# A change to a kernel

A Trainium2 kernel in Tile for eight cores. Each change is traced through the code before it is run; then its result is given, and at the end why.

## The inputs

From the reference program:

~~~python
kernel_name = 'mk_macaron_d1_jaxref_r4_378460'
~~~

The reference program's inputs, by name, type and shape, before any split over the cores:

~~~text
L0_attn_x: bfloat16 [8, 1024, 256]
L0_attn_W_attn: bfloat16 [768, 256]
L0_attn_b_attn: bfloat16 [768]
L0_attn_W_proj: bfloat16 [256, 256]
L0_attn_b_proj: bfloat16 [256]
L0_attn_rel_emb: bfloat16 [32, 16]
L0_ffn_in_proj_w: bfloat16 [768, 256]
L0_ffn_in_proj_b: bfloat16 [768]
L0_ffn_out_proj_w: bfloat16 [256, 256]
L0_ffn_out_proj_b: bfloat16 [256]
L0_ffn_ln1_g: bfloat16 [256]
L0_ffn_ln1_b: bfloat16 [256]
L0_ffn_ln2_g: bfloat16 [256]
L0_ffn_ln2_b: bfloat16 [256]
L0_ffn_wg: bfloat16 [256, 8]
L0_ffn_w1: bfloat16 [8, 256, 1024]
L0_ffn_b1: bfloat16 [8, 1024]
L0_ffn_w2: bfloat16 [8, 1024, 256]
L0_ffn_b2: bfloat16 [8, 256]
~~~

## The kernel

This version passes the check below.

~~~python
import math
from contextlib import nullcontext
import ml_dtypes
import numpy as np
import concourse.bass as bass
import concourse.tile as tile
from concourse import mybir
F32 = mybir.dt.float32
BF = mybir.dt.bfloat16
ACT = mybir.ActivationFunctionType
ALU = mybir.AluOpType
AX = mybir.AxisListType
NCH = 8
LN_EPS = 1e-5
CAP = 1024.0
LIMIT = 72.0
def input_shard_spec():
    ax = ("core_a", "core_b", "hbm")
    return {
        "L0_ffn_w1": (ax, None, None),
        "L0_ffn_b1": (ax, None),
        "L0_ffn_w2": (ax, None, None),
        "L0_ffn_b2": (ax, None),
    }
def _bf_consts():
    p = np.arange(128)
    l, i = p // 16, p % 16
    ident = np.eye(128)
    m1 = (l[:, None] == l[None, :]) & (i[:, None] < i[None, :])
    sel = l[:, None] == np.arange(8)[None, :]
    l64 = np.arange(128) % 8
    rows = (np.arange(128) < 64)[:, None]
    la = (l64[:, None] == l[None, :]) & rows
    lb = (l64[:, None] < l[None, :]) & rows
    k = np.arange(256) % 32
    mask = np.where((p[:, None] % 32) // 8 == k[None, :] // 8, 0.0, -30000.0)
    bones = p[:, None] // 16 == np.arange(8)[None, :]
    return np.concatenate([ident, m1, sel, la, lb, ident[::-1], mask, bones], axis=1).astype(ml_dtypes.bfloat16)
def _lc_table():
    l = np.arange(128) // 16
    r = np.arange(64)
    out = np.zeros((8, 64, 128))
    for c in range(8):
        out[c] = ((r % 8)[:, None] == l[None, :]) & ((r // 8) < c)[:, None]
    return out.astype(ml_dtypes.bfloat16)
def _f_consts():
    return np.broadcast_to(np.arange(8.0), (128, 8)).astype(np.float32)
def _t5_consts():
    t = np.arange(384)
    delta = t - 127
    rp = np.maximum(delta, 0).astype(np.int32)
    with np.errstate(divide="ignore"):
        lg = np.log(rp.astype(np.float32) / np.float32(16) + np.float32(1e-10)).astype(np.float32)
    large = 16 + (lg / np.float32(math.log(8)) * np.float32(16)).astype(np.int32)
    large = np.minimum(large, 31)
    bucket = np.where(rp < 16, rp, large)
    oh = (bucket[None, :] == np.arange(32)[:, None]).astype(np.float32)
    valid = np.broadcast_to((delta >= 0).astype(np.float32), (32, 384))
    return np.concatenate([oh, valid], axis=1).astype(ml_dtypes.bfloat16)
def kernel(tc, ins, outs):
    nc = tc.nc
    out = outs[0]
    with (
        tc.tile_pool(name="const", bufs=1) as cst,
        tc.tile_pool(name="big", bufs=1) as big,
        tc.tile_pool(name="work", bufs=2) as wk,
        tc.tile_pool(name="small", bufs=2) as sm,
        tc.tile_pool(name="dram", bufs=1, space=bass.MemoryType.DRAM) as dram,
        tc.tile_pool(name="ps2", bufs=2, space=bass.MemoryType.PSUM) as ps2,
        tc.tile_pool(name="ps1", bufs=3, space=bass.MemoryType.PSUM) as ps1,
        tc.tile_pool(name="psa", bufs=1, space=bass.MemoryType.PSUM) as psa,
    ):
        _body(tc, nc, ins, out, cst, big, wk, sm, dram, ps2, ps1, psa)
def _body(tc, nc, ins, out, cst, big, wk, sm, dram, ps2, ps1, psa):
    pid = nc.partition_id()
    nc.scalar.preload_act_table_set("natural_log_exp_and_others")
    x = ins["L0_attn_x"]
    def mm(dtype=F32):
        if dtype == F32:
            return ps1.tile([128, 512], F32, tag="mm", name="mm")
        return ps1.tile([128, 1024], BF, tag="mm", name="mmb")
    def sc2(name):
        return ps2.tile([128, 2, 512], F32, tag="sc", name=name)
    xall = big.tile([128, NCH, 256], BF, name="xall", tag="xall")
    xv = x[:, :, :].rearrange("l (j c i) d -> l c i j d", j=8, c=8)
    for l in range(8):
        eng = nc.sync if l % 2 == 0 else nc.scalar
        eng.dma_start(
            out=xall[16 * l : 16 * l + 16, :, :],
            in_=xv[l, bass.ds(pid, 1), :, :, :].rearrange("o i j d -> (o i) j d"),
        )
    cb = cst.tile([128, 912], BF, name="cb")
    nc.sync.dma_start(out=cb[:], in_=nc.inline_tensor(_bf_consts(), name="cbt")[:, :])
    ident = cb[:, 0:128]
    m1 = cb[:, 128:256]
    sel = cb[:, 256:264]
    la = cb[0:64, 264:392]
    lb = cb[0:64, 392:520]
    flip = cb[:, 520:648]
    maskt = cb[:, 648:904]
    bones = cb[:, 904:912]
    hm = cst.tile([128, 8, 128], BF, name="hm")
    nc.gpsimd.tensor_copy(hm[:], bones.unsqueeze(2).to_broadcast([128, 8, 128]))
    wnat = big.tile([128, 16, 256], BF, name="wnat", tag="s8a")
    nc.scalar.dma_start(out=wnat[:, 0:6, :], in_=ins["L0_ffn_in_proj_w"][:, :].rearrange("(m p) d -> p m d", p=128))
    nc.sync.dma_start(out=wnat[:, 6:8, :], in_=ins["L0_ffn_out_proj_w"][:, :].rearrange("(m p) d -> p m d", p=128))
    w12 = big.tile([128, 4096], BF, name="w12", tag="s8b")
    w1n = w12[:, 0:2048].rearrange("p (k f) -> p k f", k=2)
    w2n = w12[:, 2048:4096].rearrange("p (m d) -> p m d", m=8)
    nc.sync.dma_start(out=w1n, in_=ins["L0_ffn_w1"][0, :, :].rearrange("(k p) f -> p k f", p=128))
    nc.sync.dma_start(out=w2n, in_=ins["L0_ffn_w2"][0, :, :].rearrange("(m p) d -> p m d", p=128))
    iota8 = cst.tile([128, 8], F32, name="iota8")
    nc.sync.dma_start(out=iota8[:], in_=nc.inline_tensor(_f_consts(), name="cft")[:, :])
    lc = cst.tile([64, 128], BF, name="lc")
    lct = nc.inline_tensor(_lc_table(), name="lct")
    nc.sync.dma_start(out=lc[:], in_=lct[bass.ds(pid, 1), :, :].rearrange("o p f -> (o p) f"))
    nc.sync.dma_start(out=wnat[:, 8:14, :], in_=ins["L0_attn_W_attn"][:, :].rearrange("(m p) d -> p m d", p=128))
    nc.sync.dma_start(out=wnat[:, 14:16, :], in_=ins["L0_attn_W_proj"][:, :].rearrange("(m p) d -> p m d", p=128))
    t5 = cst.tile([32, 768], BF, name="t5")
    nc.sync.dma_start(out=t5[:], in_=nc.inline_tensor(_t5_consts(), name="t5t")[:, :])
    def colvec(ap, m, name):
        raw = cst.tile([128, m], BF, name=name + "_b")
        with nc.allow_non_contiguous_dma("bias vector"):
            nc.gpsimd.dma_start(out=raw[:], in_=ap.rearrange("(m p) -> p m", p=128))
        return raw
    def rowbc(ap, name, n=128):
        raw = cst.tile([n, 256], BF, name=name)
        nc.gpsimd.dma_start(out=raw[:], in_=ap.rearrange("(o d) -> o d", o=1).to_broadcast([n, 256]))
        return raw
    ipb_b = colvec(ins["L0_ffn_in_proj_b"][:], 6, "ipb")
    obbr = rowbc(ins["L0_ffn_out_proj_b"][:], "obbr", 1)
    g1_b = colvec(ins["L0_ffn_ln1_g"][:], 2, "g1")
    b1ln_c = colvec(ins["L0_ffn_ln1_b"][:], 2, "b1ln")
    wg_b = cst.tile([128, 2, 8], BF, name="wg_b")
    nc.gpsimd.dma_start(out=wg_b[:], in_=ins["L0_ffn_wg"][:, :].rearrange("(k p) e -> p k e", p=128))
    fb1_b = colvec(ins["L0_ffn_b1"][0, :], 8, "fb1")
    fb2 = cst.tile([1, 256], BF, name="fb2")
    nc.gpsimd.dma_start(out=fb2[:], in_=ins["L0_ffn_b2"][:, :])
    g1bc = rowbc(ins["L0_ffn_ln1_g"][:], "g1bc")
    b1bc = rowbc(ins["L0_ffn_ln1_b"][:], "b1bc")
    g2bc = rowbc(ins["L0_ffn_ln2_g"][:], "g2bc")
    b2bc = rowbc(ins["L0_ffn_ln2_b"][:], "b2bc")
    abv_b = colvec(ins["L0_attn_b_attn"][512:768], 2, "abv")
    pbbc = rowbc(ins["L0_attn_b_proj"][:], "pbbc")
    emb = cst.tile([32, 16], BF, name="emb")
    nc.gpsimd.dma_start(out=emb[:], in_=ins["L0_attn_rel_emb"][:, :])
    embT = cst.tile([128, 32], BF, name="embT")
    onec = cst.tile([128, 1], BF, name="onec")
    nc.vector.memset(onec[:], 1.0)
    qb_b = cst.tile([128, 2], BF, name="qb_b")
    nc.gpsimd.memset(qb_b[:], 0.0)
    with nc.allow_non_contiguous_dma("bias vector"):
        for j in range(NCH):
            nc.sync.dma_start(out=embT[16 * j : 16 * j + 16, :], in_=ins["L0_attn_rel_emb"][:, :].rearrange("b h -> h b"))
        nc.gpsimd.dma_start(out=qb_b[:], in_=ins["L0_attn_b_attn"][0:256].rearrange("(g p) -> p g", p=128))
    ipb = cst.tile([128, 2], F32, name="ipb")
    g1c = cst.tile([128, 2], F32, name="g1c")
    qb = cst.tile([128, 2], F32, name="qb")
    g2h, b2h = g2bc, b2bc
    wgs = cst.tile([128, 2, 8], BF, name="wgs")
    nc.gpsimd.tensor_copy(ipb[:], ipb_b[:, 0:2])
    nc.gpsimd.tensor_copy(g1c[:], g1_b[:])
    for k in range(2):
        nc.gpsimd.tensor_scalar(wgs[:, k, :], wg_b[:, k, :], g1c[:, k : k + 1], None, ALU.mult)
    nc.gpsimd.tensor_copy(qb[:], qb_b[:])
    nc.gpsimd.tensor_scalar(g2h[:], g2bc[:], 0.5, None, ALU.mult)
    nc.gpsimd.tensor_scalar(b2h[:], b2bc[:], 0.5, None, ALU.mult)
    eps = cst.tile([128, 1], F32, name="eps")
    nc.vector.memset(eps[:], LN_EPS)
    ones = cst.tile([1, 128], BF, name="ones")
    nc.vector.memset(ones[:], 1.0)
    obr = cst.tile([1, 256], BF, name="obr")
    pbb = cst.tile([128, 256], F32, name="pbb")
    def ln_stats(src, mv, j):
        st = sm.tile([128, 6], F32, tag="bst", name="bst", bufs=4)
        nc.vector.bn_stats(st[:], src)
        nc.vector.bn_aggr(mv[:, j, :], st[:])
    def ln_rstd(mv, n, name, nmr=False):
        lnv = sm.tile([128, n], F32, tag="lnv%d" % n, name="lnv", bufs=3)
        rs = sm.tile([128, n], F32, tag="rs%s%d" % (name, n), name="rs", bufs=3)
        nc.scalar.activation(lnv[:], mv[:, 0:n, 1], ACT.Ln, bias=eps[:])
        nc.scalar.activation(rs[:], lnv[:], ACT.Exp, scale=-0.5)
        if not nmr:
            return rs
        nm = sm.tile([128, n], F32, tag="nm%s%d" % (name, n), name="nm", bufs=3)
        nc.vector.scalar_tensor_tensor(nm[:], mv[:, 0:n, 0], -1.0, rs[:], ALU.mult, ALU.mult)
        return rs, nm
    def evac(eng, dst, src):
        if eng == "v":
            nc.vector.tensor_copy(dst, src)
        else:
            nc.scalar.copy(dst, src)
    ipT = big.tile([128, 2, 768], BF, name="ipT")
    owT = big.tile([128, 2, 256], BF, name="owT")
    waqk = big.tile([128, 2, 2, 256], BF, name="waqk")
    waV = big.tile([128, 2, 256], BF, name="waV")
    wpT = big.tile([128, 2, 256], BF, name="wpT")
    w1T = big.tile([128, 8, 256], BF, name="w1T", tag="s4")
    def transpose_to(dst_list, src_list):
        pt = mm(BF)
        for n, s in enumerate(src_list):
            nc.tensor.transpose(pt[:, 128 * n : 128 * n + 128], s, ident)
        for eng, dst, a, b, rr in dst_list:
            src = pt[:, 128 * a : 128 * b]
            if rr:
                src = src.rearrange(rr[0], **rr[1])
            evac(eng, dst, src)
    def prep_inproj():
        for k in range(2):
            transpose_to(
                [("v" if k else "s", ipT[:, k, :], 0, 6, None)],
                [wnat[:, m, 128 * k : 128 * k + 128] for m in range(6)],
            )
    def prep_outproj():
        transpose_to(
            [("v", owT[:].rearrange("p k d -> p (k d)"), 0, 4, None)],
            [wnat[:, 6 + m, 128 * k : 128 * k + 128] for k in range(2) for m in range(2)],
        )
        ps = mm()
        for k in range(2):
            nc.tensor.matmul(ps[0:1, 0:256], lhsT=ipb_b[:, 4 + k : 5 + k], rhs=owT[:, k, :], start=(k == 0), stop=(k == 1))
        nc.vector.tensor_tensor(obr[:], ps[0:1, 0:256], obbr[:], ALU.add)
    G = [list(range(8))]
    payload = big.tile([128, 2, 256], BF, name="payload")
    brow = big.tile([1, 256], BF, name="brow")
    wall = big.tile([128, 8, 512], BF, name="wall")
    ball = big.tile([8, 256], BF, name="ball")
    cnts = [big.tile([8, 64], BF, name="cnt%d" % f) for f in range(2)]
    cntg = [big.tile([64, 64], BF, name="cntg%d" % f) for f in range(2)]
    xs = [big.tile([128, 2, 256], BF, name="xs%d" % j, tag="xs%d" % j) for j in range(4)]
    xr = [big.tile([128, 2, 256], BF, name="xr%d" % j) for j in range(4)]
    ysn = {}
    yr = [big.tile([128, 2, 256], BF, name="yr%d" % j) for j in range(4)]
    fing = [big.tile([128, 2, 8, 256], BF, name="fing%d" % j) for j in range(4)]
    wgb = cst.tile([128, 8], F32, name="wgb")
    def prep_gate():
        ps = mm()
        for k in range(2):
            nc.tensor.matmul(ps[:, 0:8], lhsT=b1ln_c[:, k : k + 1].to_broadcast([128, 128]), rhs=wg_b[:, k, :], start=(k == 0), stop=(k == 1))
        nc.vector.tensor_copy(wgb[:], ps[:, 0:8])
    def prep_expert(cc, sem):
        for q in range(2):
            transpose_to(
                [("s" if q else "v", w1T[:, 4 * q : 4 * q + 4, :].rearrange("p m d -> p (m d)"), 0, 8, None)],
                [w1n[:, k, 128 * (4 * q + m) : 128 * (4 * q + m) + 128] for m in range(4) for k in range(2)],
            )
            yield
        wraw = big.tile([128, 2, 256], BF, name="wraw", tag="ue")
        for db in range(2):
            ps = mm()
            for m in range(8):
                nc.tensor.matmul(ps[:, 0:256], lhsT=w1T[:, m, 128 * db : 128 * db + 128], rhs=w2n[:, m, :], start=(m == 0), stop=(m == 7))
            nc.vector.tensor_scalar(payload[:, db, :], ps[:, 0:256], g1c[:, db : db + 1], None, ALU.mult)
            nc.scalar.copy(wraw[:, db, :], ps[:, 0:256])
            yield
        ps = mm()
        for k in range(2):
            nc.tensor.matmul(ps[0:1, 0:256], lhsT=b1ln_c[:, k : k + 1], rhs=wraw[:, k, :], start=(k == 0), stop=False)
        for m in range(8):
            nc.tensor.matmul(ps[0:1, 0:256], lhsT=fb1_b[:, m : m + 1], rhs=w2n[:, m, :], start=False, stop=(m == 7))
        nc.vector.tensor_tensor(brow[:], ps[0:1, 0:256], fb2[:], ALU.add)
        cc.remote_dma_broadcast_einops(wall[:], payload[:].rearrange("p k d -> p (k d)"), remote_sem=sem, repeat="R p f -> S p R f")
        n = 16
        n += cc.remote_dma_broadcast_einops(ball[:], brow[:], remote_sem=sem, repeat="R p f -> S (R p) f")
        cc.wait_inc(sem, n, acquire=[wall[:], ball[:]])
        yield
    def prep_attn():
        transpose_to(
            [("s" if w else "v", waqk[:, w].rearrange("p k d -> p (k d)"), 4 * w, 4 * w + 4, None) for w in range(2)],
            [wnat[:, 8 + 2 * w + m, 128 * k : 128 * k + 128] for w in range(2) for k in range(2) for m in range(2)],
        )
        yield
        transpose_to(
            [("v", waV[:].rearrange("p k d -> p (k d)"), 0, 4, None), ("s", wpT[:].rearrange("p k d -> p (k d)"), 4, 8, None)],
            [wnat[:, 12 + 2 * w + m, 128 * k : 128 * k + 128] for w in range(2) for k in range(2) for m in range(2)],
        )
        yield
        ps = mm()
        for k in range(2):
            nc.tensor.matmul(ps[:, 0:256], lhsT=abv_b[:, k : k + 1].to_broadcast([128, 128]), rhs=wpT[:, k, :], start=(k == 0), stop=(k == 1))
        nc.vector.tensor_tensor(pbb[:], ps[:, 0:256], pbbc[:], ALU.add)
        yield
    etab = big.tile([128, 16, 256], BF, name="etab")
    def prep_t5():
        ps = mm()
        nc.tensor.matmul(ps[0:16, 0:384], lhsT=emb[:], rhs=t5[:, 0:384], start=True, stop=True)
        ne31 = sm.tile([16, 1], F32, tag="ne31", name="ne31")
        nc.vector.tensor_scalar(ne31[:], embT[0:16, 31:32], -1.0, None, ALU.mult)
        fe = wk.tile([16, 384], F32, tag="r", name="fe", bufs=3)
        nc.scalar.activation(fe[:], ps[0:16, 0:384], ACT.Exp, bias=ne31[:])
        fb = wk.tile([16, 384], BF, tag="pr", name="fb", bufs=3)
        nc.vector.tensor_tensor(fb[:], fe[:], t5[0:16, 384:768], ALU.mult)
        fd = dram.tile([16, 384], BF, name="fd")
        nc.sync.dma_start(out=fd[:], in_=fb[:])
        base = fd[:]
        src = bass.AP(tensor=base.tensor, offset=base.offset, ap=[[1, 128], [384, 16], [1, 256]])
        nc.sync.dma_start(out=etab[:], in_=src)
        safe_limit()
        yield
    class State:
        pass
    def ffn_state(f):
        S = State()
        S.f = f
        S.ps, S.last = {}, {}
        S.mT = {}
        S.ohd = dram.tile([8, 1024], BF, name="ohd%d" % f)
        S.y1r = big.tile([128, NCH, 256], BF, name="y1r", tag="y1r")
        S.y1T = big.tile([128, NCH, 2, 128], BF, name="y1T", tag="y1T")
        S.oh = big.tile([128, 8, 8], BF, name="oh", tag="oh")
        S.gv = big.tile([128, 8], F32, name="gv", tag="gv")
        S.lg = big.tile([128, 8, 8], F32, name="lg", tag="lg")
        S.idx = big.tile([128, 8, 8], mybir.dt.uint32, name="idx", tag="idx")
        S.mx = big.tile([128, 8, 8], F32, name="mx", tag="mx")
        S.ohT = big.tile([8, 1024], BF, name="ohT", tag="ohT")
        return S
    def ffn_a(S, p, xin, pre=None):
        js = [2 * p, 2 * p + 1]
        j0 = 2 * p
        hs = slice(j0, j0 + 2)
        def bank(name):
            return sc2(name)[:, 0, :] if S.f == 0 else mm()
        mv = sm.tile([128, 2, 2], F32, tag="mv0", name="mv0", bufs=3)
        for a, j in enumerate(js):
            if pre:
                pre(j)
            ln_stats(xin[j], mv, a)
        rs = ln_rstd(mv, 2, "0")
        yield
        xn = wk.tile([128, 2, 256], BF, tag="xn", name="xn", bufs=4)
        for a, j in enumerate(js):
            nc.vector.tensor_scalar(xn[:, a, :], xin[j], mv[:, a, 0:1], rs[:, a : a + 1], ALU.subtract, ALU.mult)
        pt = mm(BF)
        for a in range(2):
            for k in range(2):
                nc.tensor.transpose(pt[:, 256 * a + 128 * k : 256 * a + 128 * k + 128], xn[:, a, 128 * k : 128 * k + 128], ident)
        xnT = wk.tile([128, 2, 2, 128], BF, tag="xnT", name="xnT", bufs=3)
        nc.scalar.copy(
            xnT[:].rearrange("p a k (i l) -> p (a k) l i", l=8),
            pt[:, 0:512].rearrange("p (c l i) -> p c l i", l=8, i=16),
        )
        yield
        qk = wk.tile([128, 4, 256], BF, tag="qk", name="qk", bufs=3)
        for w in range(2):
            ps = mm()
            for m in range(2):
                for k in range(2):
                    nc.tensor.matmul(
                        ps[:, 256 * m : 256 * m + 256], lhsT=ipT[:, k, 256 * w + 128 * m : 256 * w + 128 * m + 128], rhs=xnT[:, :, k, :], start=(k == 0), stop=(k == 1)
                    )
            if w == 0:
                for m in range(2):
                    nc.scalar.activation(qk[:, m, :], ps[:, 256 * m : 256 * m + 256], ACT.Identity, bias=ipb[:, m : m + 1])
            else:
                nc.vector.tensor_copy(qk[:, 2:4, :].rearrange("p m t -> p (m t)"), ps[:])
        yield
        v = wk.tile([128, 2, 256], BF, tag="v", name="v", bufs=4)
        ps = mm()
        for a in range(2):
            for k in range(2):
                nc.tensor.matmul(ps[:, 256 * a : 256 * a + 256], lhsT=xnT[:, a, k, :], rhs=ipT[:, k, 512:768], start=(k == 0), stop=(k == 1))
        nc.scalar.copy(v[:].rearrange("p a d -> p (a d)"), ps[:])
        yield
        smax = sm.tile([128, 2, 4], F32, tag="smax", name="smax", bufs=3)
        s_sb = wk.tile([128, 2, 4, 32], F32, tag="s_sb", name="s_sb", bufs=3)
        for par in range(2):
            sc = bank("sc")
            nc.tensor.matmul(sc[:, 0:128], lhsT=ident, rhs=maskt[:, 0:128], start=True, stop=False, skip_group_check=True)
            for a in range(2):
                for hp in range(2):
                    for b in range(4):
                        c0 = 128 * a + 32 * b
                        nc.tensor.matmul(
                            sc[32 * b : 32 * b + 32, 64 * a + 32 * hp : 64 * a + 32 * hp + 32],
                            lhsT=qk[64 * par : 64 * par + 64, hp, c0 : c0 + 32],
                            rhs=qk[64 * par : 64 * par + 64, 2 + hp, c0 : c0 + 32],
                            start=False,
                            stop=True,
                            skip_group_check=True,
                        )
            scv = sc[:, 0:128].rearrange("p (g k) -> p g k", k=32)
            nc.vector.tensor_reduce(smax[:, par, :], scv, AX.X, ALU.max)
            nc.vector.tensor_tensor(s_sb[:, par], scv, smax[:, par, :].unsqueeze(2).to_broadcast([128, 4, 32]), ALU.subtract)
        yield
        pr = wk.tile([128, 8, 32], BF, tag="pr", name="pr", bufs=3)
        nc.scalar.activation(pr[:].rearrange("p g k -> p (g k)"), s_sb[:].rearrange("p r g k -> p (r g k)"), ACT.Exp, scale=0.125)
        ssum = sm.tile([128, 8], F32, tag="ssum", name="ssum", bufs=3)
        nc.vector.tensor_reduce(ssum[:], pr[:], AX.X, ALU.add)
        nc.vector.reciprocal(ssum[:], ssum[:])
        nc.vector.tensor_tensor(pr[:], pr[:], ssum[:].unsqueeze(2).to_broadcast([128, 8, 32]), ALU.mult)
        pT = wk.tile([128, 256], BF, tag="pT", name="pT", bufs=3)
        nc.vector.transpose(pT[:], pr[:].rearrange("p g k -> p (g k)"))
        yield
        oTs = wk.tile([128, 4, 128], BF, tag="oTs", name="oTs", bufs=3)
        for b in range(4):
            oT = bank("oT")
            for par in range(2):
                for a in range(2):
                    for hp in range(2):
                        h = 2 * hp + par
                        nc.tensor.matmul(
                            oT[64 * par : 64 * par + 64, 64 * a + 32 * hp : 64 * a + 32 * hp + 32],
                            lhsT=v[32 * b : 32 * b + 32, a, 64 * h : 64 * h + 64],
                            rhs=pT[32 * b : 32 * b + 32, 32 * (4 * par + 2 * a + hp) : 32 * (4 * par + 2 * a + hp) + 32],
                            start=True,
                            stop=True,
                            tile_position=(32 * b, 64 * par),
                        )
            src = oT[:, 0:128].rearrange("p (g i l) -> p g l i", g=4, i=4)
            dst = oTs[:].rearrange("p g (l i) -> p g l i", l=8)[:, :, :, 4 * b : 4 * b + 4]
            evac("v" if b % 2 else "s", dst, src)
            if b == 1:
                yield
        yield
        mv1 = sm.tile([128, 2, 2], F32, tag="mv1", name="mv1", bufs=3)
        if S.f == 0:
            r = wk.tile([128, 2, 256], F32, tag="r", name="r", bufs=3)
        rp = bank("r") if S.f == 0 else mm()[:]
        for a in range(2):
            ra = rp[:, 256 * a : 256 * a + 256]
            nc.tensor.matmul(ra, lhsT=ident, rhs=xn[:, a, :], start=True, stop=False)
            nc.tensor.matmul(ra, lhsT=ones[:], rhs=obr[:], start=False, stop=False)
            for hp in range(2):
                nc.tensor.matmul(ra, lhsT=oTs[:, 2 * a + hp, :], rhs=owT[:, hp, :], start=False, stop=(hp == 1))
        if S.f == 0:
            nc.scalar.copy(r[:].rearrange("p a d -> p (a d)"), rp)
        else:
            r = rp.rearrange("p (a d) -> p a d", a=2)
        for a in range(2):
            ln_stats(r[:, a, :], mv1, a)
        rs1 = ln_rstd(mv1, 2, "1")
        yield
        yn = wk.tile([128, 2, 256], BF, tag="v", name="yn", bufs=4)
        for a in range(2):
            nc.vector.tensor_scalar(yn[:, a, :], r[:, a, :], mv1[:, a, 0:1], rs1[:, a : a + 1], ALU.subtract, ALU.mult)
        pt = mm(BF)
        for a in range(2):
            for k in range(2):
                nc.tensor.transpose(pt[:, 256 * a + 128 * k : 256 * a + 128 * k + 128], yn[:, a, 128 * k : 128 * k + 128], ident)
        evac("v" if S.f else "s", S.y1T[:, hs].rearrange("p a k t -> p (a k t)"), pt[:, 0:512])
        yv = S.y1r[:, hs, :]
        nc.gpsimd.tensor_tensor(yv, yn[:], g1bc[:].unsqueeze(1).to_broadcast([128, 2, 256]), ALU.mult)
        nc.gpsimd.tensor_tensor(yv, yv, b1bc[:].unsqueeze(1).to_broadcast([128, 2, 256]), ALU.add)
        yield
        ps = mm()
        for a, j in enumerate(js):
            for k in range(2):
                nc.tensor.matmul(ps[:, 8 * a : 8 * a + 8], lhsT=S.y1T[:, j, k, :], rhs=wgs[:, k, :], start=(k == 0), stop=(k == 1))
        nc.vector.tensor_tensor(S.lg[:, hs, :], ps[:, 0:16].rearrange("p (a e) -> p a e", e=8), wgb[:].unsqueeze(1).to_broadcast([128, 2, 8]), ALU.add)
        for j in js:
            nc.vector.max_with_indices(S.mx[:, j, :], S.idx[:, j, :], S.lg[:, j, :])
        nc.vector.tensor_tensor(S.oh[:, hs, :], iota8[:].unsqueeze(1).to_broadcast([128, 2, 8]), S.idx[:, hs, 0:1].to_broadcast([128, 2, 8]), ALU.is_equal)
        pt = mm(BF)
        for a, j in enumerate(js):
            nc.tensor.transpose(pt[0:8, 128 * a : 128 * a + 128], S.oh[:, j, :], ident)
        nc.vector.tensor_copy(S.ohT[:, 128 * j0 : 128 * j0 + 256], pt[0:8, 0:256])
        if p < 3:
            nc.sync.dma_start(out=S.ohd[:, 128 * j0 : 128 * j0 + 256], in_=S.ohT[:, 128 * j0 : 128 * j0 + 256])
        dl = sm.tile([128, 2, 8], F32, tag="dl", name="dl")
        nc.vector.tensor_tensor(dl[:], S.lg[:, hs, :], S.mx[:, hs, 0:1].to_broadcast([128, 2, 8]), ALU.subtract)
        nc.scalar.activation(dl[:], dl[:], ACT.Exp)
        nc.vector.tensor_reduce(S.gv[:, hs], dl[:], AX.X, ALU.add)
        nc.vector.reciprocal(S.gv[:, hs], S.gv[:, hs])
        yield
    def counts_send(S, f, cc, cnt_sem):
        ps = mm()
        ohf = S.oh[:].rearrange("p j e -> p (j e)")
        nc.tensor.matmul(ps[0:8, 0:64], lhsT=sel, rhs=ohf, start=True, stop=True)
        nc.vector.tensor_copy(cnts[f][:], ps[0:8, 0:64])
        n = cc.remote_dma_broadcast_einops(cntg[f][:], cnts[f][:], remote_sem=cnt_sem, repeat="R p f -> S (R p) f")
        cc.wait_inc(cnt_sem, n, acquire=[cntg[f][:]])
    def counts_recv(S, f):
        ohf = S.oh[:].rearrange("p j e -> p (j e)")
        ps = mm()
        lo = ps[:, 0:64]
        cg = cntg[f]
        mms = [(m1, ohf, lo), (lc[:], cg[:], lo)]
        for s in range(1, 8):
            mms.append((la, cg[:, 0 : 64 - 8 * s], ps[:, 8 * s : 64]))
        for jp in range(8):
            mms.append((lb, cg[:, 8 * jp : 8 * jp + 8].unsqueeze(1).to_broadcast([64, 8, 8]), lo.rearrange("p (j e) -> p j e", e=8)))
        for n_, (l_, r_, o_) in enumerate(mms):
            nc.tensor.matmul(o_, lhsT=l_, rhs=r_, start=(n_ == 0), stop=(n_ == len(mms) - 1), skip_group_check=True)
        kp = sm.tile([128, 8, 8], F32, tag="kp", name="kp")
        nc.vector.scalar_tensor_tensor(kp[:], lo.rearrange("p (j e) -> p j e", e=8), CAP, S.oh[:], ALU.is_lt, ALU.mult)
        S.gk = big.tile([128, 8], F32, name="gk", tag="gk")
        nc.vector.tensor_reduce(S.gk[:], kp[:], AX.X, ALU.add)
        nc.vector.tensor_tensor(S.gk[:], S.gk[:], S.gv[:], ALU.mult)
    def ffn_moe(S, j):
        xm = wk.tile([128, 2, 8, 128], BF, tag="xm", name="xm", bufs=3)
        if j < 6:
            if j % 2 == 0:
                S.mT[j // 2] = mp = wk.tile([128, 8, 256], BF, tag="mT", name="mT")
                base = S.ohd[:]
                src = bass.AP(tensor=base.tensor, offset=base.offset + 128 * j, ap=[[0, 128], [1024, 8], [1, 256]])
                nc.sync.dma_start(out=mp[:], in_=src)
            mT = S.mT[j // 2][:, :, 128 * (j % 2) : 128 * (j % 2) + 128]
        else:
            if j == 6:
                S.mT[3] = wk.tile([128, 8, 256], BF, tag="mT", name="mT")
            mT = S.mT[3][:, :, 128 * (j - 6) : 128 * (j - 5)]
            for q in range(2):
                ps = mm()
                for e in range(4):
                    nc.tensor.matmul(ps[:, 128 * e : 128 * e + 128], lhsT=ident[0:8, 4 * q + e : 4 * q + e + 1].to_broadcast([8, 128]), rhs=S.ohT[:, 128 * j : 128 * j + 128], start=True, stop=True)
                nc.scalar.copy(mT[:, 4 * q : 4 * q + 4, :], ps[:].rearrange("p (e t) -> p e t", e=4))
        for k in range(2):
            nc.vector.tensor_tensor(xm[:, k, :, :], S.y1T[:, j, k, :].unsqueeze(1).to_broadcast([128, 8, 128]), mT, ALU.mult)
        yield
        if j % 2 == 0:
            S.bank = sc2("me")
        ps = S.bank[:, 0, 256 * (j % 2) : 256 * (j % 2) + 256]
        n = 0
        for e in range(8):
            for k in range(2):
                nc.tensor.matmul(ps[:, 0:256], lhsT=xm[:, k, e, :], rhs=wall[:, e, 256 * k : 256 * k + 256], start=(n == 0), stop=False)
                n += 1
        S.last[j] = nc.tensor.matmul(ps[:, 0:256], lhsT=S.ohT[:, 128 * j : 128 * j + 128], rhs=ball[:], start=False, stop=True)
        S.ps[j] = ps[:, 0:256]
        yield
    def ffn_b1(S, j, mv, a):
        r2 = wk.tile([128, 256], F32, tag="r2", name="r2", bufs=4)
        nc.vector.scalar_tensor_tensor(r2[:], S.ps[j], S.gk[:, j : j + 1], S.y1r[:, j, :], ALU.mult, ALU.add)
        ln_stats(r2[:], mv, a)
        return r2
    def ffn_b2(r2, mv, rs, a):
        z = wk.tile([128, 256], BF, tag="z", name="z")
        rs, nm = rs
        nc.scalar.activation(z[:], r2[:], ACT.Identity, bias=nm[:, a : a + 1], scale=rs[:, a : a + 1])
        nc.vector.tensor_tensor(z[:], z[:], g2h[:], ALU.mult)
        return z
    D = State()
    D.o, D.near, D.av, D.score = {}, {}, {}, {}
    nrm = cst.tile([128, 2, 128], BF, name="nrm")
    thr = cst.tile([128, 1], F32, name="thr")
    flag = cst.tile([128, 1], mybir.dt.int32, name="flag")
    def safe_limit():
        d = sm.tile([128, 32], F32, tag="emd", name="emd", bufs=1)
        rg = sm.tile([128, 2], F32, tag="emr", name="emr", bufs=1)
        nc.vector.tensor_tensor(d[:], embT[:], embT[:, 31:32].to_broadcast([128, 32]), ALU.subtract)
        nc.vector.tensor_reduce(rg[:, 0:1], d[:], AX.X, ALU.max)
        nc.vector.tensor_reduce(rg[:, 1:2], d[:], AX.X, ALU.min)
        nc.vector.scalar_tensor_tensor(rg[:, 0:1], rg[:, 1:2], -1.0, rg[:, 0:1], ALU.mult, ALU.max)
        nc.vector.tensor_scalar(rg[:, 0:1], rg[:, 0:1], -4.0, 4.0 * LIMIT, ALU.mult, ALU.add)
        nc.vector.tensor_scalar(rg[:, 0:1], rg[:, 0:1], 0.0, None, ALU.max)
        nc.vector.tensor_tensor(thr[:], rg[:, 0:1], rg[:, 0:1], ALU.mult)
    def safe_check():
        pt = mm(BF)
        for s in range(2):
            nc.tensor.transpose(pt[:, 128 * s : 128 * s + 128], nrm[:, s, :], ident)
        m2 = sm.tile([128, 2], F32, tag="m2", name="m2", bufs=1)
        nc.vector.tensor_reduce(m2[:], pt[:, 0:256].rearrange("p (s t) -> p s t", s=2), AX.X, ALU.max)
        nc.vector.tensor_tensor(m2[:, 0:1], m2[:, 0:1], m2[:, 1:2], ALU.mult)
        ok = sm.tile([128, 1], BF, tag="ok", name="ok", bufs=1)
        nc.vector.tensor_tensor(ok[:], m2[:, 0:1], thr[:], ALU.is_le)
        ps = mm()
        nc.tensor.matmul(ps[:, 0:1], lhsT=ok[:].to_broadcast([128, 128]), rhs=onec[:], start=True, stop=True)
        nc.vector.tensor_scalar(flag[:], ps[:, 0:1], 127.5, None, ALU.is_lt)
    def slow_attention(rv):
        kT, qT, vv, osl = D.kT, D.qT, D.vv, D.osl
        with tc.If(rv > 0):
            ps = mm()
            nc.tensor.matmul(ps[0:16, 0:384], lhsT=emb[:], rhs=t5[:, 0:384], start=True, stop=True)
            t1 = wk.tile([128, 1024], F32, tag="xm", name="sl1", bufs=3)
            fl, neg = t1[0:16, 0:384], t1[0:16, 384:768]
            nc.vector.tensor_scalar(fl, ps[0:16, 0:384], embT[0:16, 31:32], None, ALU.subtract)
            nc.vector.tensor_tensor(fl, fl, t5[0:16, 384:768], ALU.mult)
            nc.vector.tensor_scalar(neg, t5[0:16, 384:768], 1.0, 30000.0, ALU.subtract, ALU.mult)
            nc.vector.tensor_tensor(fl, fl, neg, ALU.add)
            fld = dram.tile([16, 384], F32, name="fld")
            nc.sync.dma_start(out=fld[:], in_=fl)
            ltd = dram.tile([16, 128, 256], F32, name="ltd")
            b = fld[:]
            src = bass.AP(tensor=b.tensor, offset=b.offset, ap=[[384, 16], [1, 128], [1, 256]])
            nc.sync.dma_start(out=ltd[:], in_=src)
            with tc.For_i(0, 2) as g:
                with tc.For_i(0, 8) as r:
                    lt = wk.tile([128, 1024], F32, tag="xm", name="lt", bufs=3)
                    nc.sync.dma_start(
                        out=lt[:, 0:256], in_=ltd[:].rearrange("(g r) p x -> g r p x", r=8)[bass.ds(g, 1), bass.ds(r, 1), :, :].rearrange("o q p x -> (o q p) x")
                    )
                    kq = wk.tile([128, 2, 8, 128], BF, tag="mT", name="slkq")
                    nc.vector.tensor_tensor(
                        kq[:, 0],
                        qT[:, bass.ds(g, 1), :].rearrange("p o (j t) -> p (o j) t", t=128),
                        hm[:, bass.ds(r, 1), :].to_broadcast([128, 8, 128]),
                        ALU.mult,
                    )
                    nc.vector.tensor_copy(kq[:, 1], kT[:, bass.ds(g, 1), :].rearrange("p o (j t) -> p (o j) t", t=128))
                    qg = kq[:, 0].rearrange("p a b -> p (a b)")
                    kg = kq[:, 1].rearrange("p a b -> p (a b)")
                    for j in range(NCH):
                        L = 128 * (j + 1)
                        sc = sc2("ssl")
                        scf = sc[:].rearrange("p a b -> p (a b)")
                        for c0 in range(0, L, 512):
                            c1 = min(L, c0 + 512)
                            nc.tensor.matmul(
                                scf[:, c0:c1],
                                lhsT=qg[:, 128 * j : 128 * j + 128],
                                rhs=kg[:, c0:c1],
                                start=True,
                                stop=True,
                            )
                        s = wk.tile([128, 1024], F32, tag="xm", name="sls", bufs=3)
                        for kb in range(j + 1):
                            w = slice(128 * kb, 128 * kb + 128)
                            if kb >= j - 1:
                                x0 = 128 * (j - kb)
                                nc.vector.scalar_tensor_tensor(s[:, w], scf[:, w], 0.25, lt[:, x0 : x0 + 128], ALU.mult, ALU.add)
                            else:
                                nc.vector.tensor_scalar(s[:, w], scf[:, w], 0.25, None, ALU.mult)
                        mx = sm.tile([128, 1], F32, tag="slm", name="slm")
                        nc.vector.tensor_reduce(mx[:], s[:, 0:L], AX.X, ALU.max)
                        nc.vector.tensor_scalar(mx[:], mx[:], -1.0, None, ALU.mult)
                        p = wk.tile([128, 8, 128], BF, tag="p", name="slp", bufs=4)
                        pf = p[:].rearrange("p a b -> p (a b)")
                        nc.scalar.activation(pf[:, 0:L], s[:, 0:L], ACT.Exp, bias=mx[:])
                        pt = mm(BF)
                        for kb in range(j + 1):
                            nc.tensor.transpose(pt[:, 128 * kb : 128 * kb + 128], p[:, kb, :], ident)
                        pq = wk.tile([128, 8, 128], BF, tag="p", name="slq", bufs=4)
                        nc.vector.tensor_copy(pq[:].rearrange("p a b -> p (a b)")[:, 0:L], pt[:, 0:L])
                        ps = mm()
                        vg = vv[:].rearrange("p j (g r) d -> p j g r d", r=8)
                        for kb in range(j + 1):
                            nc.tensor.matmul(ps[:, 0:17], lhsT=pq[:, kb, :], rhs=vg[:, kb, bass.ds(g, 1), bass.ds(r, 1), :].rearrange("p o q d -> p (o q d)"), start=(kb == 0), stop=(kb == j))
                        rc = sm.tile([128, 1], F32, tag="slr", name="slr")
                        nc.vector.reciprocal(rc[:], ps[:, 16:17])
                        og = osl[:].rearrange("p j (g r d) -> p j g r d", g=2, r=8)
                        nc.vector.tensor_scalar(og[:, j, bass.ds(g, 1), bass.ds(r, 1), :].rearrange("p o q d -> p (o q d)"), ps[:, 0:16], rc[:], None, ALU.mult)
    def attn_in(p, pin=None):
        kT, qT, vv = D.kT, D.qT, D.vv
        pt = mm(BF)
        with tc.issue_after(pin.ins) if pin else nullcontext():
            for w, idn in ((0, ident), (1, flip)):
                for k in range(2):
                    for a in range(2):
                        n = 4 * w + 2 * k + a
                        nc.tensor.matmul(
                            pt[:, 128 * n : 128 * n + 128],
                            lhsT=xr[p][:, a, 128 * k : 128 * k + 128],
                            rhs=idn,
                            is_transpose=True,
                            start=True,
                            stop=True,
                        )
        xT = wk.tile([128, 2, 2, 256], BF, tag="xT", name="xT")
        for w in range(2):
            nc.vector.tensor_copy(xT[:, w].rearrange("p k t -> p (k t)"), pt[:, 512 * w : 512 * w + 512])
        tj = slice(256 * p, 256 * p + 256)
        for w in range(2):
            ps = mm()
            for g in range(2):
                for k in range(2):
                    nc.tensor.matmul(
                        ps[:, 256 * g : 256 * g + 256],
                        lhsT=waqk[:, w, k, 128 * g : 128 * g + 128],
                        rhs=xT[:, w, k, :],
                        start=(k == 0),
                        stop=(k == 1),
                    )
            pv = ps[:].rearrange("p (g t) -> p g t", g=2)
            if w == 0:
                nc.vector.tensor_tensor(qT[:, :, tj], pv, qb[:].unsqueeze(2).to_broadcast([128, 2, 256]), ALU.add)
            else:
                nc.scalar.copy(kT[:, :, tj], pv)
        ps = mm()
        for a in range(2):
            for k in range(2):
                nc.tensor.matmul(ps[:, 256 * a : 256 * a + 256], lhsT=xT[:, 1, k, 128 * a : 128 * a + 128], rhs=waV[:, k, :], start=(k == 0), stop=(k == 1))
        nc.vector.tensor_copy(vv[:, 2 * p : 2 * p + 2, :, 0:16], ps[:].rearrange("p (a h d) -> p a h d", a=2, d=16))
    def norms(p):
        ps = mm()
        sq = wk.tile([128, 2, 2, 256], BF, tag="sq", name="sq", bufs=1)
        tj = slice(256 * p, 256 * p + 256)
        for s, dst in ((0, D.qT), (1, D.kT)):
            nc.gpsimd.tensor_tensor(sq[:, s], dst[:, :, tj], dst[:, :, tj], ALU.mult)
            for a in range(2):
                for g in range(2):
                    c = 32 * s + 16 * a + 8 * g
                    nc.tensor.matmul(ps[:, c : c + 8], lhsT=sq[:, s, g, 128 * a : 128 * a + 128], rhs=bones, start=True, stop=True)
        nc.vector.tensor_copy(nrm[:, 0, 32 * p : 32 * p + 32], ps[:, 0:32])
        for j in (2 * p, 2 * p + 1):
            c = 32 + 16 * (j % 2)
            if j == 0:
                nc.vector.tensor_copy(nrm[:, 1, 0:16], ps[:, c : c + 16])
            else:
                nc.vector.tensor_tensor(nrm[:, 1, 16 * j : 16 * j + 16], nrm[:, 1, 16 * j - 16 : 16 * j], ps[:, c : c + 16], ALU.max)
    def attn(j):
        kT, qT, vv = D.kT, D.qT, D.vv
        avt = psa.tile([128, 512], F32, tag="av", name="av")
        D.av[j] = avt
        av = avt[:, 0:272].rearrange("p (h d) -> p h d", d=17)
        first = [True]
        def weighted(kb, g, pm):
            for r in range(8):
                h = 8 * g + r
                nc.tensor.matmul(
                    av[:, h, :],
                    lhsT=pm[:, r, :],
                    rhs=vv[:, kb, h, :],
                    start=first[0],
                    stop=(kb == j),
                    skip_group_check=True,
                )
                first[0] = False
        qz = wk.tile([128, 2, 8, 128], BF, tag="qz", name="qz")
        for g in range(2):
            nc.vector.tensor_tensor(qz[:, g], qT[:, g, 128 * j : 128 * j + 128].unsqueeze(1).to_broadcast([128, 8, 128]), hm[:], ALU.mult)
        pend = []
        for kb in range(j, -1, -1):
            for g in range(2):
                sc = sc2("sca")
                for b in range(2):
                    D.score[j] = nc.tensor.matmul(
                        sc[:, b, :],
                        lhsT=kT[:, g, 128 * kb : 128 * kb + 128],
                        rhs=qz[:, g, 4 * b : 4 * b + 4, :].rearrange("p r t -> p (r t)"),
                        start=True,
                        stop=True,
                    )
                p = wk.tile([128, 8, 128], BF, tag="p", name="p", bufs=4)
                nc.scalar.activation(p[:].rearrange("p g t -> p (g t)"), sc[:].rearrange("p a b -> p (a b)"), ACT.Exp, scale=0.25)
                if kb >= j - 1:
                    x0 = 0 if kb == j else 128
                    D.near[j] = nc.vector.tensor_tensor(p[:], p[:], etab[:, 8 * g : 8 * g + 8, x0 : x0 + 128], ALU.mult)
                pend.append((kb, g, p))
                if len(pend) > 2:
                    weighted(*pend.pop(0))
                yield
        for t in pend:
            weighted(*t)
        rec = sm.tile([128, 16], F32, tag="rec", name="rec")
        nc.vector.reciprocal(rec[:], av[:, :, 16])
        D.o[j] = o = wk.tile([128, 16, 16], BF, tag="o", name="o", bufs=4)
        nc.vector.tensor_tensor(o[:], av[:, :, 0:16], rec[:].unsqueeze(2).to_broadcast([128, 16, 16]), ALU.mult)
        yield
    def attn_out(j, avt=None):
        of = D.o[j][:].rearrange("p h d -> p (h d)")
        if j % 2 == 0:
            ysn[j // 2] = wk.tile([128, 2, 256], BF, tag="ys", name="ys")
        nc.vector.copy_predicated(of, flag[:].to_broadcast([128, 256]), D.osl[:, j, :])
        if avt is None:
            avt = mm()
        for k in range(2):
            nc.tensor.matmul(avt[:, 128 * k : 128 * k + 128], lhsT=of[:, 128 * k : 128 * k + 128], rhs=ident, start=True, stop=True)
        oT2 = wk.tile([128, 2, 128], BF, tag="oT2", name="oT2")
        nc.vector.tensor_copy(oT2[:].rearrange("p k t -> p (k t)"), avt[:, 0:256])
        for k in range(2):
            nc.tensor.matmul(avt[:, 256:512], lhsT=oT2[:, k, :], rhs=wpT[:, k, :], start=(k == 0), stop=(k == 1))
        nc.vector.tensor_tensor(ysn[j // 2][:, j % 2, :], avt[:, 256:512], pbb[:], ALU.add)
        yield
    def run(*lanes):
        live = [tuple(l) + (1,) * (3 - len(l)) for l in lanes]
        t = 0
        while live:
            for lane in list(live):
                if t >= lane[1] and (t - lane[1]) % lane[2] == 0:
                    try:
                        next(lane[0])
                    except StopIteration:
                        live.remove(lane)
            t += 1
    def chain(*gens):
        for g in gens:
            yield from g
    so = [wall[:], ball[:], cntg[0][:], cntg[1][:]]
    so += [t[:] for t in xr] + [t[:] for t in yr] + [t[:] for t in fing]
    E = mybir.EngineType
    with tc.collective(replica_groups=G, shared_outs=so, sems=19) as cc:
        sems = list(cc.sems)
        sem_w, sem_c, sem_x, sem_y, sem_f = sems[0], sems[1:3], sems[3:7], sems[7:11], sems[11:19]
        S1 = ffn_state(0)
        xin1 = [xall[:, j, :] for j in range(NCH)]
        def prep0():
            prep_outproj()
            yield
            prep_gate()
            yield
        aa = [ffn_a(S1, p, xin1) for p in range(4)]
        next(aa[0])
        prep_inproj()
        run((aa[0], 0), (aa[1], 2), (aa[2], 4), (aa[3], 6), (chain(prep0(), prep_expert(cc, sem_w), prep_attn(), prep_t5()), 0))
        counts_send(S1, 0, cc, sem_c[0])
        x1 = big.tile([128, NCH, 256], F32, name="x1", tag="s8a")
        nc.gpsimd.tensor_tensor(x1[:], xall[:], b2h[:].unsqueeze(1).to_broadcast([128, NCH, 256]), ALU.add)
        kq = big.tile([128, 2, 2, 1024], BF, name="kq", tag="s8b")
        D.qT, D.kT = kq[:, 0], kq[:, 1]
        D.vv = big.tile([128, NCH, 16, 17], BF, name="vv", tag="s4")
        nc.gpsimd.memset(D.vv[:, :, :, 16:17], 1.0)
        osl = big.tile([128, NCH, 256], BF, name="osl", tag="xall")
        nc.gpsimd.memset(osl[:], 0.0)
        D.osl = osl
        def ffn1_pair(p):
            js = [2 * p, 2 * p + 1]
            mv = sm.tile([128, 2, 2], F32, tag="mv2", name="mv2")
            r2s = []
            ms = [ffn_moe(S1, j) for j in js]
            for m in ms:
                next(m)
            yield
            next(ms[0])
            next(ms[1])
            if p == 0:
                counts_recv(S1, 0)
            for a, j in enumerate(js):
                r2s.append(ffn_b1(S1, j, mv, a))
                yield
            rs = ln_rstd(mv, 2, "2", True)
            yield
            mv3 = sm.tile([128, 2, 2], F32, tag="mv3", name="mv3")
            for a, j in enumerate(js):
                z = ffn_b2(r2s[a], mv, rs, a)
                nc.vector.tensor_tensor(x1[:, j, :], z[:], x1[:, j, :], ALU.add)
                ln_stats(x1[:, j, :], mv3, a)
            rs, nm = ln_rstd(mv3, 2, "3", True)
            yield
            for a, j in enumerate(js):
                nc.scalar.activation(xs[p][:, a, :], x1[:, j, :], ACT.Identity, bias=nm[:, a : a + 1], scale=rs[:, a : a + 1])
            n = cc.remote_dma_broadcast_einops(xr[p][:].rearrange("p a d -> p (a d)"), xs[p][:].rearrange("p a d -> p (a d)"), remote_sem=sem_x[p], rearrange="R (S p) f -> S (R p) f")
            cc.wait_inc(sem_x[p], n, acquire=[xr[p][:]])
            yield
        def attn_send(p):
            n = cc.remote_dma_broadcast_einops(yr[p][:].rearrange("p a d -> p (a d)"), ysn[p][:].rearrange("p a d -> p (a d)"), remote_sem=sem_y[p], rearrange="R (S p) f -> S (R p) f")
            cc.wait_inc(sem_y[p], n, acquire=[yr[p][:]])
        def attn_pair(p):
            for j in (2 * p, 2 * p + 1):
                yield from attn(j)
                yield from attn_out(j, D.av[j] if j == 7 else None)
            attn_send(p)
            yield
        def ret(ps_):
            for p in ps_:
                for a in range(2):
                    j = 2 * p + a
                    nc.vector.tensor_tensor(x1[:, j, :], x1[:, j, :], yr[p][:, a, :], ALU.add)
            yield
        def tail_bias(js):
            for j in js:
                nc.gpsimd.tensor_tensor(x1[:, j, :], x1[:, j, :], b2h[:], ALU.add)
            yield
        xin2 = [x1[:, j, :] for j in range(NCH)]
        S2 = ffn_state(1)
        def add_y(j):
            nc.vector.tensor_tensor(x1[:, j, :], x1[:, j, :], yr[j // 2][:, j % 2, :], ALU.add)
        def a2(p):
            yield from ffn_a(S2, p, xin2, add_y)
            yield from tail_bias([2 * p, 2 * p + 1])
        def idle(n):
            for _ in range(n):
                yield
        def finish():
            safe_check()
            yield
        run(*[(ffn1_pair(p), 3 * p) for p in range(4)])
        attn_in(0, S1.last[7])
        for j in range(4):
            g = attn(j)
            next(g)
            if j:
                attn_in(j, D.score[j])
                norms(j - 1)
                if j == 3:
                    norms(3)
                    safe_check()
            run((g, 0))
        rv = nc.values_load(flag[0:1, 0:1], min_val=0, max_val=1)
        slow_attention(rv)
        for j in range(4):
            run((attn_out(j), 0))
            if j % 2:
                attn_send(j // 2)
        run((chain(attn_pair(2), attn_pair(3)), 0), (a2(0), 3, 2), (a2(1), 30, 2))
        run((a2(2), 0), (a2(3), 5), (chain(ffn_moe(S2, 0), ffn_moe(S2, 1)), 2))
        counts_send(S2, 1, cc, sem_c[1])
        fin = [big.tile([128, 2, 256], BF, name="fin%d" % p, tag="xs%d" % p) for p in range(4)]
        def ffn2_pair(p):
            js = [2 * p, 2 * p + 1]
            if p:
                ms = [ffn_moe(S2, j) for j in js]
                next(ms[0])
                next(ms[1])
                next(ms[0])
                next(ms[1])
            yield
            mv = sm.tile([128, 2, 2], F32, tag="mv2", name="mv2")
            r2s = [ffn_b1(S2, j, mv, a) for a, j in enumerate(js)]
            rs = ln_rstd(mv, 2, "2", True)
            yield
            for a, j in enumerate(js):
                z = ffn_b2(r2s[a], mv, rs, a)
                nc.vector.tensor_tensor(fin[p][:, a, :], z[:], x1[:, j, :], ALU.add)
                n = cc.remote_dma_broadcast_einops(fing[p][:, a], fin[p][:, a, :], remote_sem=sem_f[j], repeat="R p f -> S p R f")
                cc.wait_inc(sem_f[j], n, acquire=[fing[p][:, a]])
            for l in range(8):
                nc.sync.dma_start(
                    out=out[l, 256 * p : 256 * p + 256, :].rearrange("(c i) d -> i c d", i=16),
                    in_=fing[p][16 * l : 16 * l + 16].rearrange("p j c d -> p (j c) d"),
                )
            yield
        gens = [ffn2_pair(p) for p in range(4)]
        next(gens[0])
        next(gens[1])
        counts_recv(S2, 1)
        next(gens[0])
        for p in range(4):
            if p + 2 < 4:
                next(gens[p + 2])
            if p + 1 < 4:
                next(gens[p + 1])
            next(gens[p])
~~~

## The check

Each version is built for the chip and then run in the instruction-level simulator with its race detector on. The run must end, and the outputs must be finite and agree with the reference within bounds. A version can fail by a data race, a semaphore race, a deadlock, NaN or inf, wrong values, a read of memory that it has not written, or a refusal by the build. The simulator fills memory that was never written with NaN and refuses most reads of bytes that still belong to an earlier tile. Tile gives a tile its slot at its first write; tiles of one tag take their slots in the order in which the code first writes them, while other ready work may be reordered; a deadlock over slots is found when the kernel is built.

## Change 1, to the kernel above

~~~diff
--- before.py
+++ after.py
@@ -5,6 +5,7 @@
 import concourse.bass as bass
 import concourse.tile as tile
 from concourse import mybir
+from concourse.libnrt import PhysicalAddress, get_dma_mask_from_physical, logical_to_physical_core_id
 F32 = mybir.dt.float32
 BF = mybir.dt.bfloat16
 ACT = mybir.ActivationFunctionType
@@ -891,14 +892,25 @@
             for a, j in enumerate(js):
                 z = ffn_b2(r2s[a], mv, rs, a)
                 nc.vector.tensor_tensor(fin[p][:, a, :], z[:], x1[:, j, :], ALU.add)
-                n = cc.remote_dma_broadcast_einops(fing[p][:, a], fin[p][:, a, :], remote_sem=sem_f[j], repeat="R p f -> S p R f")
-                cc.wait_inc(sem_f[j], n, acquire=[fing[p][:, a]])
+            yield
+        def collect(ps_):
+            for arm in tc.SwitchCoreId([mybir.EngineType.Pool], n=128):
+                rank = arm.logical % 8
+                chip = arm.logical - rank
+                phys = [logical_to_physical_core_id(chip + r, arm.node_id_4) for r in range(8)]
+                masks = [get_dma_mask_from_physical(q, phys[0]) for q in phys]
+                dst = PhysicalAddress.from_phys(phys[0])
+                for p in ps_:
+                    for a in range(2):
+                        cc.remote_dma(fing[p][:, a, rank, :], fin[p][:, a, :], remote_sem=sem_f[p], pid=dst.pnc, routing_id=arm.pa.rid, dma_engine_mask=masks[rank])
+                    if rank == 0:
+                        cc.wait_inc(sem_f[p], 2 * sum(m.bit_count() for m in masks), acquire=[fing[p][:]])
+        def store(p):
             for l in range(8):
                 nc.sync.dma_start(
                     out=out[l, 256 * p : 256 * p + 256, :].rearrange("(c i) d -> i c d", i=16),
                     in_=fing[p][16 * l : 16 * l + 16].rearrange("p j c d -> p (j c) d"),
                 )
-            yield
         gens = [ffn2_pair(p) for p in range(4)]
         next(gens[0])
         next(gens[1])
@@ -910,3 +922,6 @@
             if p + 1 < 4:
                 next(gens[p + 1])
             next(gens[p])
+        collect(range(4))
+        for p in range(4):
+            store(p)
~~~

### Trace

1. The diff, hunk by hunk.
 - The import adds `PhysicalAddress`, `get_dma_mask_from_physical` and `logical_to_physical_core_id`.
 - `ffn2_pair` loses the per-`j` broadcast of `fin[p][:, a, :]` into `fing[p][:, a]`, and the `cc.wait_inc(sem_f[j], n, ...)` that went with it. It now yields right after the `fin` adds.
 - A new `collect(ps_)` opens `tc.SwitchCoreId` on Pool. In each arm it issues `cc.remote_dma` from `fin` to `fing[p][:, a, rank, :]`, signalling `sem_f[p]`. The wait sits under `if rank == 0:`.
 - A new `store(p)` holds the eight output DMAs from `fing[p]`.
 - The tail adds `collect(range(4))`, then `store(0)` to `store(3)`.

2. Generator counts. `ffn2_pair` yields after the moe part, after `ln_rstd`, and after the `for a, j` loop, which makes three. `gens[0]` gets two `next` calls before the loop and one in trip p=0. `gens[1]` gets one before the loop, one in trip 0 and one in trip 1. `gens[2]` gets trips 0, 1 and 2. `gens[3]` gets trips 1, 2 and 3. Each generator gets three, so none raises StopIteration and every `fin[p]` is written by `nc.vector.tensor_tensor(fin[p][:, a, :], z[:], x1[:, j, :], ALU.add)` before `collect`.

3. Shapes. `fing[p]` is `[128, 2, 8, 256]`, so `fing[p][:, a, rank, :]` is `[128, 256]`, the same as `fin[p][:, a, :]`. Both are BF. In the old form `repeat="R p f -> S p R f"` put sender R at index R of dimension 2, and the new slot is `rank`. The layout on the receiving core is the same. In `store`, `p j c d -> p (j c) d` gives 16 × 16 × 256 per `l`, against `out[l, 256p:256p+256]` seen as `i c d`, 16 × 16 × 256. These match.

4. Which cores receive? `phys` lists the physical ids of ranks 0 to 7 of the chip, and `dst = PhysicalAddress.from_phys(phys[0])` is the same in all eight arms. Rank 0 sends to itself, rank 3 sends to `phys[0]`, and rank 7 sends to `phys[0]`. For p=0, a=0, rank 3's data goes to `fing[0][:, 0, 3, :]` on core 0. No call names another destination.

5. Semaphore arithmetic on core 0. Each p sees two DMAs from each of eight senders, each with mask `masks[rank]`. The wait is for `2 * sum(m.bit_count() for m in masks)`. If each send adds the bit count of its mask, the total is exactly what arrives. In the old code one eight-sender broadcast of `payload` counts `n = 16`, which is two per sender. The builder's lines for `remote_dma` are not printed, so the unit is not proven here. Since the wait is for the full sum over both sends, no partial set of increments within that count satisfies it.

6. Could two users share one semaphore? `sem_f` is `sems[11:19]`, and nothing before `collect` touches it now that the broadcasts are gone. Entries 0 to 3 serve p = 0 to 3. Entries 4 to 7 are idle. `sem_y` is `sems[7:11]`, a disjoint slice. No mixing shows.

7. Ordering of `fin` before the send. `fin[p]` is written on VectorE and read by a DMA issued from Pool. Both accesses name the same tile, so Tile derives that dependency, and the switch arms are traced after the writes. On the receiving side, only core 0's arm has `acquire=[fing[p][:]]`, and `store` names the same tile on the sync queue. For core 0 this closes the race question, given that the switch carries its dependencies out to following instructions.

8. Tile tags. `fin%d` still takes tag `xs%d`, whose earlier holder is `xs[p]`. Its last reader is the `sem_x` broadcast, long before. `fing%d` keeps its own tag with bufs=1 in `big`. No space is added.

9. What do cores 1 to 7 store? `store(p)` is outside the switch, so every core runs it. On core 3 the reads are `in_=fing[p][16 * l : 16 * l + 16]` for l = 0 to 7, which covers all 128 partitions of the tile. Who wrote those bytes on core 3? In the passing code it was the broadcast, which reached every S. Now step 4 shows that all destinations are `phys[0]`. The other lines that name `fing` are its declaration and the `so` list, and neither writes. There is no memset. So nothing on core 3 ever fills `fing[0]` to `fing[3]`.

10. Does an earlier tile lie under those bytes? The tag `fing%d` is used once per j, so the region has no earlier tenant. It holds the never-written fill, which is NaN. The store DMA is a plain BF copy: it copies 8 × 4 pieces, the whole of core 3's `out`, as NaN. Cores 1, 2 and 4 to 7 do the same.

11. Does some line limit the output to core 0? `out = outs[0]` is a per-core argument in a program that all eight run, and the passing kernel filled it in full on each core from its own gathered copy. `input_shard_spec` speaks of inputs only. No printed line says that only rank 0's output counts. Whether the comparison reads all eight copies is not printed, and this is the one thing that could save the version.

12. Is there a hang on cores 1 to 7? They have no `wait_inc` on `sem_f` in their arms. Their sync-queue stores have nothing remote to wait for and simply run. All senders reach `collect` after their own `fin` adds, so core 0's wait is fed. No cycle shows.

13. Weighing. Core 0 looks right: layout, slot and count all agree. Cores 1 to 7 read `fing` unwritten and store it on every schedule, and with the NaN fill this surfaces as non-finite output rather than finite wrong numbers. The unprinted remote-DMA unit and switch semantics are only possible faults and rank lower. The forecast is NaN in the outputs of the cores that never receive. The remaining doubt is whether those cores' outputs are examined, and whether the failure is reported as an unwritten read instead.

Verdict before the run: it produces NaN or inf (chance of passing: 35 in 100).

### Result

The version read memory that it had not written, or went out of bounds.

~~~text
concourse.bass_interp.WorkerFailure: Worker process crashed during simulation: 2 (exit code 1), 3 (exit code 1), 4 (exit code 1), 5 (exit code 1), 6 (exit code 1), 7 (exit code 1), 8 (exit code 1)
Worker 2 raised RuntimeError: Attempt to read data for sbuf tensor fing0_237 (id: 65) accessed memory that's uninitialized
(The other workers' errors are in this exception's `raised`, and on stderr.)
~~~

## Trying a fix

Step 9 found it. Workers 2 to 8 are the seven cores other than `phys[0]`, likely counted from one; `fing0_237` is `fing[0]`, first read by `store(0)`. The repair must confine all four stores to the receiving core. A runtime branch round them keeps the gather.

~~~diff
--- before.py
+++ after.py
@@ -924,4 +924,5 @@
             next(gens[p])
         collect(range(4))
-        for p in range(4):
-            store(p)
+        with tc.If(pid < 1):
+            for p in range(4):
+                store(p)
~~~

Only the core with `pid` 0 now reads `fing`, and its stores still wait for the counts announced in its arm, so the unwritten read is gone. The price is that `out` stays unwritten on cores 1 to 7. If the check compares every core's copy, that shows as missing or non-finite output. A smaller risk is `pid` as a branch condition, which no printed line uses. Chance of passing: 52 in 100.

The patched version passed the check.

The pass confirms that the unwritten read is gone and that the comparison does not need the outputs of cores 1 to 7; it was not run on a chip. The patch cures the fault and keeps the gather, but gives up any `out` on those seven cores. "must confine" is too strong: sends to every core would also have supplied the bytes. `pid` served as a branch condition.

## Why change 1 failed

The deciding rule comes from the check: a `dma_start`'s read of never-written SBUF is refused. In the passing kernel the `repeat="R p f -> S p R f"` broadcast filled `fing[p][:, a]` on every core before that core's output DMAs.

On a chip (not run) the stores of the failing version would likely copy stale bytes into `out` on seven cores; rank 0's result would not be touched.

The trace in hindsight. Step 9 decided it, on step 4, and both hold. The cause is right; the predicted form is not.

Step 10's "it copies 8 × 4 pieces, the whole of core 3's `out`, as NaN" is false: the first read was refused, so no NaN reached `out`. Step 12's "simply run" is false for the same reason, and so are step 10's "Cores 1, 2 and 4 to 7 do the same" and, in step 13, "and store it on every schedule" and "surfaces as non-finite output rather than finite wrong numbers".

Steps 5 and 7 rested on unprinted lines. A reader after the join waits for the largest count over the arms, which settles 7. The patched version keeps the count in `collect` and passes, which supports 5. The same pass settles step 11's doubt: seven cores store nothing and the outputs are accepted. Its "this is the one thing that could save the version" is false: the read is refused before any output is compared.

To carry over. When an all-core broadcast is replaced by sends to one core, check every later read of the destination on the cores that no longer receive, including stores left outside the rank switch. A repair that skips those stores leaves the other cores' outputs unwritten, so it rests on nobody needing them.
